# A change to a kernel

A Trainium2 kernel in Tile. Each change is traced through the code before it is run; then its result is given, and at the end why.

## The inputs

From the reference program:

~~~python
kernel_name = 'mk_xattn_ffn_d2_seqx_r4_0a30f8'
~~~

The reference program's inputs, by name, type and shape:

~~~text
x: float32 [16, 112, 256]
ctx_1024: float32 [16, 375, 256]
mask_BxS_bk1: bool [16, 112]
L0_xattn_Wq: float32 [256, 1024]
L0_xattn_Wk: float32 [256, 1024]
L0_xattn_Wv: float32 [256, 1024]
L0_xattn_Wo: float32 [1024, 256]
L0_xattn_bo: float32 [256]
L0_ffn_gate_w: float32 [2, 256]
L0_ffn_w1: float32 [2, 256, 1024]
L0_ffn_b1: float32 [2, 1024]
L0_ffn_w2: float32 [2, 1024, 256]
L0_ffn_b2: float32 [2, 256]
L0_ffn_sw1: float32 [256, 1024]
L0_ffn_sb1: float32 [1024]
L0_ffn_sw2: float32 [1024, 256]
L0_ffn_sb2: float32 [256]
L1_ffn_weight_int8: int8 [256, 256]
L1_ffn_weight_scale: float32 [256, 1]
L1_ffn_bias: float32 [256]
~~~

## The kernel

This version passes the check below.

~~~python
from collections import deque
from contextlib import ExitStack
import concourse.bass as bass
import concourse.tile as tile
from concourse import bass_isa, mybir
from concourse._compat import with_exitstack
from concourse.masks import make_identity
F32 = mybir.dt.float32
I32 = mybir.dt.int32
BF16 = mybir.dt.bfloat16
I8 = mybir.dt.int8
U8 = mybir.dt.uint8
AF = mybir.ActivationFunctionType
ALU = mybir.AluOpType
AX = mybir.AxisListType
PSUM = bass.MemoryType.PSUM
P = 128
B, S, D = 16, 112, 256
SK = 375
KC, NKC = 125, 3
H, DH = 16, 64
INNER = H * DH
HID = 1024
DC = D // P
MC = INNER // P
FC = HID // P
GB = 2
NG = B // GB
GT = GB * S
EPS_LN = 1e-5
EPS_Q = 1e-5
NEG_BIG = 1e9
QSCALE = DH ** -0.5
ESCALE = D ** -0.5
ROUND = 1.5 * 2.0**23
UN = 4
UD = INNER // UN
WARM = 4
RSQRT_SEED = 0x5F3759DF
@with_exitstack
def tile_kernel(
    ctx: ExitStack,
    tc: tile.TileContext,
    x,
    ctx_in,
    mask_t,
    wq,
    wk,
    wv,
    wo,
    bo,
    gate_wt,
    w1,
    b1_t,
    w2,
    b2_t,
    sw1,
    sb1_t,
    sw2,
    sb2_t,
    wi8_t,
    wscale,
    bias,
    out,
):
    nc = tc.nc
    ctx.enter_context(tc.manual_schedule())
    wpool = ctx.enter_context(tc.tile_pool(name="weights", bufs=1))
    const = ctx.enter_context(tc.tile_pool(name="const", bufs=1))
    ctxp = ctx.enter_context(tc.tile_pool(name="ctx", bufs=5))
    tmp = ctx.enter_context(tc.tile_pool(name="tmp", bufs=2))
    small = ctx.enter_context(tc.tile_pool(name="small", bufs=4))
    first_att = ExitStack()
    awpool = first_att.enter_context(tc.tile_pool(name="att_weights", bufs=1))
    act = first_att.enter_context(tc.tile_pool(name="act", bufs=2))
    ps_sc = ctx.enter_context(tc.tile_pool(name="ps_sc", bufs=2, space=PSUM))
    ps_pp = ctx.enter_context(tc.tile_pool(name="ps_pp", bufs=1, space=PSUM))
    ps_gen = ctx.enter_context(tc.tile_pool(name="ps_gen", bufs=3, space=PSUM))
    def gen(name):
        return ps_gen.tile([P, 512], F32, tag="gen", name=name)
    def turned(name):
        return ps_pp.tile([P, 512], F32, tag="pp", name=name)
    xall = const.tile([S, B, D], F32, tag="x", name="x")
    xs = [xall[:, b, :] for b in range(B)]
    ctx_nat = {}
    def load_ctx(b, again=False):
        t = ctxp.tile([KC, NKC, D], F32, tag="ctx_nat", name=f"ctx{b}_{int(again)}", bufs=3)
        nc.sync.dma_start(out=t, in_=ctx_in[b].rearrange("(c p) d -> p c d", p=KC))
        ctx_nat[b] = t
    def weight(src, name, dma, parts=1, pool=wpool):
        rows, cols = src.shape
        t = pool.tile([P, rows // P, cols], F32, tag=name, name=name)
        view = src.rearrange("(c p) n -> p c n", p=P)
        step = cols // parts
        for i in range(parts):
            sl = slice(i * step, (i + 1) * step)
            dma.dma_start(out=t[:, :, sl], in_=view[:, :, sl])
        return t
    t = ctxp.tile([KC, NKC, D], F32, tag="ctx_nat", name="ctx0_0", bufs=3)
    view = ctx_in[0].rearrange("(c p) d -> p c d", p=KC)
    nc.scalar.dma_start(out=t[:S], in_=view[:S])
    nc.sync.dma_start(out=xall[:, 0:2, :], in_=x[0:2].rearrange("b s d -> s b d"))
    nc.sync.dma_start(out=t[S:], in_=view[S:])
    ctx_nat[0] = t
    ones = const.tile([1, P], F32, tag="ones", name="ones")
    nc.vector.memset(ones, 1.0)
    nc.scalar.activation(ones[:, 0:1], ones[:, 1:2], AF.Identity)
    first_w = {
        n: awpool.tile([P, DC, INNER], F32, tag=n, name=n) for n in ("wk", "wq", "wv")
    }
    for k in range(UN):
        sl = slice(k * UD, (k + 1) * UD)
        for n, src, dma in (("wk", wk, nc.sync), ("wq", wq, nc.scalar), ("wv", wv, nc.sync)):
            dma.dma_start(
                out=first_w[n][:, :, sl], in_=src.rearrange("(c p) n -> p c n", p=P)[:, :, sl]
            )
        if k == 1:
            load_ctx(1)
    wk_sb, wq_sb, wv_sb = (first_w[n] for n in ("wk", "wq", "wv"))
    nc.sync.dma_start(out=xall[:, 2:4, :], in_=x[2:4].rearrange("b s d -> s b d"))
    wo_sb = weight(wo, "wo", nc.sync, 1, awpool)
    nc.sync.dma_start(out=xall[:, 4:, :], in_=x[4:].rearrange("b s d -> s b d"))
    sw1_sb = weight(sw1, "sw1", nc.sync)
    sw2_sb = weight(sw2, "sw2", nc.sync)
    w1_sb = [None, None]
    w2_sb = [None, None]
    for e in (1, 0):
        w1_sb[e] = weight(w1[e], f"w1_{e}", nc.sync)
        w2_sb[e] = weight(w2[e], f"w2_{e}", nc.sync)
    idle = tmp.tile([P, SK], F32, tag="e", name="idle", bufs=2)
    nc.vector.memset(idle, 0.0)
    pi = gen("pi")
    for _ in range(WARM):
        nc.tensor.matmul(pi[:, :SK], idle[:, :P], idle, start=True, stop=True)
    ident = const.tile([P, P], F32, tag="ident", name="ident")
    make_identity(nc, ident)
    def row_to_all(src, name):
        t = const.tile([S, D], F32, tag=name, name=name)
        nc.gpsimd.dma_start(out=t, in_=src.partition_broadcast(S))
        return t
    def small_const(src, name, dtype=F32):
        t = const.tile(list(src.shape), dtype, tag=name, name=name)
        nc.gpsimd.dma_start(out=t, in_=src)
        return t
    bo_bc = row_to_all(bo, "bo")
    gw_sb = small_const(gate_wt, "gate")
    b1_sb = small_const(b1_t, "b1")
    sb1_sb = small_const(sb1_t, "sb1")
    b2_sb = small_const(b2_t, "b2")
    sb2_sb = small_const(sb2_t, "sb2")
    mask_sb = small_const(mask_t, "mask", I32)
    ws_bc = row_to_all(wscale, "wscale")
    bias_bc = row_to_all(bias, "bias")
    wi8_sb = tmp.tile([P, DC, D // 4], I32, tag="m1", name="wi8")
    nc.gpsimd.dma_start(out=wi8_sb, in_=wi8_t.rearrange("(c p) n -> p c n", p=P))
    b2sum = const.tile([P, DC], F32, tag="b2sum", name="b2sum")
    negb = const.tile([S, B], F32, tag="negb", name="negb")
    wi_sb = const.tile([P, DC, D], BF16, tag="wi", name="wi")
    def late_constants():
        nc.vector.tensor_tensor(b2sum, b2_sb[:, 0, :], b2_sb[:, 1, :], ALU.add)
        nc.vector.tensor_tensor(b2sum, b2sum, sb2_sb, ALU.add)
        nc.vector.tensor_scalar(negb, mask_sb.bitcast(U8), 1.0, NEG_BIG, ALU.subtract, ALU.mult)
        nc.vector.tensor_copy(wi_sb, wi8_sb.bitcast(I8))
    waiting = deque()
    def pump(count):
        while waiting and count:
            waiting.popleft()()
            count -= 1
    def later(f):
        waiting.append(f)
    def finish(key):
        while key in open_chains:
            waiting.popleft()()
    open_chains = set()
    def chain(key, steps):
        open_chains.add(key)
        steps = list(steps)
        for f in steps[:-1]:
            later(f)
        def end():
            steps[-1]()
            open_chains.discard(key)
        later(end)
    def rsqrt(v, y, n, name):
        t = small.tile([S, n], F32, tag=f"rs_t{n}", name=f"t_{name}")
        w = small.tile([S, n], F32, tag=f"rs_w{n}", name=f"w_{name}")
        steps = [
            lambda: nc.vector.tensor_scalar(
                y.bitcast(I32), v.bitcast(I32), 1, None, ALU.logical_shift_right
            ),
            lambda: nc.vector.tensor_scalar(
                y.bitcast(I32), y.bitcast(I32), -1.0, float(RSQRT_SEED), ALU.mult, ALU.add
            ),
            lambda: nc.vector.tensor_scalar(w, v, -0.5, None, ALU.mult),
        ]
        for _ in range(3):
            if n == 1:
                steps.append(lambda: nc.vector.scalar_tensor_tensor(t, y, w, y, ALU.mult, ALU.mult))
            else:
                steps.append(lambda: nc.vector.tensor_tensor(t, y, y, ALU.mult))
                steps.append(lambda: nc.vector.tensor_tensor(t, t, w, ALU.mult))
            steps.append(
                lambda: nc.vector.scalar_tensor_tensor(y, t, 1.5, y, ALU.add, ALU.mult)
            )
        return steps
    normed = {}
    def norm(bs, name):
        n = len(bs)
        mv = small.tile([S, n, 2], F32, tag=f"mv{n}", name=f"mv_{name}_{bs[0]}")
        v = small.tile([S, n], F32, tag=f"var{n}", name=f"var_{name}_{bs[0]}")
        y = small.tile([S, n], F32, tag=f"rs_y{n}", name=f"y_{name}_{bs[0]}")
        steps = []
        for i, b in enumerate(bs):
            st = small.tile([S, 6], F32, tag="bn", name=f"bn_{name}_{b}")
            steps.append(lambda st=st, b=b: nc.vector.bn_stats(st, xs[b]))
            steps.append(lambda st=st, i=i: nc.vector.bn_aggr(mv[:, i, :], st))
        steps.append(
            lambda: nc.vector.tensor_scalar(v, mv[:, :, 1], EPS_LN, None, ALU.add)
        )
        steps += rsqrt(v, y, n, f"{name}_{bs[0]}")
        def rows(b, i):
            xn = tmp.tile([S, D], F32, tag="xn", name=f"xn_{name}_{b}", bufs=4)
            nc.vector.tensor_scalar(
                xn, xs[b], mv[:, i, 0:1], y[:, i : i + 1], ALU.subtract, ALU.mult
            )
            normed[name, b] = xn
        return steps + [lambda b=b, i=i: rows(b, i) for i, b in enumerate(bs)]
    def transposed(dst, src, name):
        pt = gen(f"pt_{name}")
        for c in range(DC):
            nc.tensor.transpose(
                pt[:, c * S : (c + 1) * S], src[:, c * P : (c + 1) * P], ident[:S, :S]
            )
        nc.scalar.copy(dst, pt[:, : DC * S].rearrange("p (c s) -> p c s", c=DC))
    ctxT, kT, vv, qT, xT0 = {}, {}, {}, {}, {}
    def ctxT_part(b, dc):
        if dc == 0:
            ctxT[b] = ctxp.tile([P, DC, SK], F32, tag="ctxT", name=f"ctxT{b}")
        pt = gen(f"pc_{b}_{dc}")
        for c in range(NKC):
            nc.tensor.transpose(
                pt[:, c * KC : (c + 1) * KC],
                ctx_nat[b][:, c, dc * P : (dc + 1) * P],
                ident[:KC, :KC],
            )
        if b == 0:
            nc.scalar.copy(ctxT[b][:, dc, :], pt[:, :SK])
        else:
            nc.vector.tensor_copy(ctxT[b][:, dc, :], pt[:, :SK])
    def make_kT(b, m, on_act):
        pk = gen(f"pk_{b}_{m}")
        for dc in range(DC):
            nc.tensor.matmul(
                pk[:, :SK],
                wk_sb[:, dc, m * P : (m + 1) * P],
                ctxT[b][:, dc, :],
                start=(dc == 0),
                stop=(dc == DC - 1),
            )
        t = act.tile([P, SK], F32, tag="kT", name=f"kT_{b}_{m}", bufs=2)
        if on_act:
            nc.scalar.copy(t, pk[:, :SK])
        else:
            nc.vector.tensor_copy(t, pk[:, :SK])
        kT[b, m] = t
    def make_v(b, k, cs):
        if cs[0] == 0:
            vv[b, k] = act.tile([KC, NKC, UD], F32, tag="v", name=f"v_{b}_{k}", bufs=1)
        pv = gen(f"pv_{b}_{k}_{cs[0]}")
        for n, c in enumerate(cs):
            for dc in range(DC):
                nc.tensor.matmul(
                    pv[:KC, n * UD : (n + 1) * UD],
                    ctxT[b][:, dc, c * KC : (c + 1) * KC],
                    wv_sb[:, dc, k * UD : (k + 1) * UD],
                    start=(dc == 0),
                    stop=(dc == DC - 1),
                )
        n = len(cs)
        nc.vector.tensor_copy(
            vv[b, k][:, cs[0] : cs[0] + n, :],
            pv[:KC, : n * UD].rearrange("p (c n) -> p c n", c=n),
        )
    def q_norm(g, at_once=False):
        bs = list(range(g * GB, (g + 1) * GB))
        steps = norm(bs, "l0")
        steps.append(
            lambda: [nc.gpsimd.tensor_tensor(xs[b], xs[b], bo_bc, ALU.add) for b in bs]
        )
        chain(("l0", g), steps)
        if at_once:
            finish(("l0", g))
    def q_turn(g, i):
        finish(("l0", g))
        if i == 0:
            xT0[g] = act.tile([P, DC, GT], F32, tag="xT0", name=f"xT0_{g}", bufs=1)
        transposed(
            xT0[g][:, :, i * S : (i + 1) * S], normed["l0", g * GB + i], f"x0_{g}_{i}"
        )
    def make_q(g, m):
        pq = gen(f"pq_{g}_{m}")
        for dc in range(DC):
            nc.tensor.matmul(
                pq[:, :GT],
                wq_sb[:, dc, m * P : (m + 1) * P],
                xT0[g][:, dc, :],
                start=(dc == 0),
                stop=(dc == DC - 1),
            )
        t = act.tile([P, GT], F32, tag="qT", name=f"qT_{g}_{m}", bufs=MC + 2)
        if m % 2:
            nc.vector.tensor_scalar(t, pq[:, :GT], QSCALE, None, ALU.mult)
        else:
            nc.scalar.mul(t, pq[:, :GT], QSCALE)
        qT[g, m] = t
    probs, pTs, oT = {}, {}, {}
    soft = {}
    def scores(u):
        b, k = divmod(u, UN)
        g, i = divmod(b, GB)
        for j2 in range(2):
            m = 2 * k + j2
            sc = ps_sc.tile([P, 2, 512], F32, tag="sc", name=f"sc_{b}_{m}")
            for j in range(2):
                r = slice(j * DH, (j + 1) * DH)
                nc.tensor.matmul(
                    sc[:S, j, :SK],
                    qT[g, m][r, i * S : (i + 1) * S],
                    kT[b, m][r, :],
                    start=True,
                    stop=True,
                )
            nmax = small.tile([S, 2], F32, tag="nmax", name=f"nmax_{b}_{m}")
            nc.vector.tensor_reduce(nmax, sc[:S, :, :SK], AX.X, ALU.max, negate=True)
            soft[u, j2] = (sc, nmax)
        probs[u] = []
    def exps(u, j2):
        sc, nmax = soft.pop((u, j2))
        den = small.tile([S, 2], F32, tag="den", name=f"den_{u}_{j2}")
        for j in range(2):
            p = act.tile([S, SK], F32, tag="p", name=f"p_{u}_{j2}_{j}", bufs=8)
            nc.scalar.activation(
                p, sc[:S, j, :SK], AF.Exp, bias=nmax[:, j : j + 1], accum_out=den[:, j : j + 1]
            )
            probs[u].append(p)
        soft[u, j2] = den
    def divide(u, j2):
        den = soft.pop((u, j2))
        rden = small.tile([S, 2], F32, tag="rden", name=f"rden_{u}_{j2}")
        nc.vector.reciprocal(rden, den)
        for j in range(2):
            p = probs[u][2 * j2 + j]
            nc.gpsimd.tensor_scalar(p, p, rden[:, j : j + 1], None, ALU.mult)
    def probs_T(p, name, on_act, pool, tag, bufs):
        pt = turned(f"pp_{name}")
        for c in range(NKC):
            nc.tensor.transpose(
                pt[:KC, c * S : (c + 1) * S], p[:, c * KC : (c + 1) * KC], ident[:S, :S]
            )
        t = pool.tile([KC, NKC * S], F32, tag=tag, name=f"pT_{name}", bufs=bufs)
        if on_act:
            nc.scalar.copy(t, pt[:KC, : NKC * S])
        else:
            nc.vector.tensor_copy(t, pt[:KC, : NKC * S])
        return t
    def unit_T(u, h):
        b, k = divmod(u, UN)
        pTs[u, h] = probs_T(probs[u][h], f"{b}_{k}_{h}", h >= 1, act, "pT", 4)
    def weighted(u):
        b, k = divmod(u, UN)
        if k == 0:
            oT[b] = act.tile([P, MC, S], F32, tag="oT", name=f"oT_{b}", bufs=1)
        pa = gen(f"pa_{b}_{k}")
        for j2 in range(2):
            for c in range(NKC):
                for j in range(2):
                    h = 2 * j2 + j
                    nc.tensor.matmul(
                        pa[j * DH : (j + 1) * DH, j2 * S : (j2 + 1) * S],
                        vv[b, k][:, c, h * DH : (h + 1) * DH],
                        pTs[u, h][:, c * S : (c + 1) * S],
                        start=(c == 0),
                        stop=(c == NKC - 1),
                    )
        nc.vector.tensor_copy(
            oT[b][:, 2 * k : 2 * k + 2, :],
            pa[:, : 2 * S].rearrange("p (c s) -> p c s", c=2),
        )
    ffn_in, masked = {}, {}
    def attention_out(b):
        po = gen(f"po_{b}")
        for m in range(MC):
            nc.tensor.matmul(
                po[:S, :D], oT[b][:, m, :], wo_sb[:, m, :], start=(m == 0), stop=(m == MC - 1)
            )
        nc.vector.tensor_tensor(xs[b], po[:S, :D], xs[b], ALU.add)
        chain(("l1", b), norm([b], "l1"))
    def ffn_turn(b):
        g, i = divmod(b, GB)
        if i == 0:
            ffn_in[g] = [
                tmp.tile([P, DC, GT], F32, tag=f"ffn_x{k}", name=f"ffn_x{k}_{g}") for k in range(2)
            ]
        finish(("l1", b))
        transposed(ffn_in[g][0][:, :, i * S : (i + 1) * S], normed["l1", b], f"x1_{b}")
    def gate(b):
        g, i = divmod(b, GB)
        xT, m1T = ffn_in[g]
        sl = slice(i * S, (i + 1) * S)
        pg = gen(f"pg_{b}")
        for dc in range(DC):
            nc.tensor.matmul(
                pg[:S, :2], xT[:, dc, sl], gw_sb[:, dc, :], start=(dc == 0), stop=(dc == DC - 1)
            )
        gs = small.tile([S, 2], F32, tag="gs", name=f"gs_{b}")
        nc.vector.tensor_copy(gs, pg[:S, :2])
        second = small.tile([S, 1], F32, tag="second", name=f"second_{b}")
        nc.vector.tensor_tensor(second, gs[:, 1:2], gs[:, 0:1], ALU.is_gt)
        m1 = tmp.tile([S, D], F32, tag="m1", name=f"m1_{b}")
        nc.gpsimd.tensor_scalar(m1, normed["l1", b], second, None, ALU.mult)
        masked[b] = m1
    def ffn_turn_masked(b):
        g, i = divmod(b, GB)
        transposed(ffn_in[g][1][:, :, i * S : (i + 1) * S], masked[b], f"m1_{b}")
    class Experts:
        def __init__(self, g):
            self.g, self.n, self.before = g, 0, None
            self.acc = None
            xT, m1T = ffn_in[g]
            self.steps = []
            for k, (src, wa, ba, wb) in enumerate(
                (
                    (xT, sw1_sb, sb1_sb, sw2_sb),
                    (m1T, w1_sb[1], b1_sb[:, 1, :], w2_sb[1]),
                    (xT, w1_sb[0], b1_sb[:, 0, :], w2_sb[0]),
                )
            ):
                self.steps += [(k, f, src, wa, ba, wb) for f in range(FC)]
        def second_layer(self, n, hT):
            _, f, _, _, _, wb = self.steps[n]
            for dc in range(DC):
                nc.tensor.matmul(
                    self.acc[:, dc, :GT],
                    wb[:, f, dc * P : (dc + 1) * P],
                    hT,
                    start=(n == 0),
                    stop=(n == len(self.steps) - 1),
                )
        def run(self, count):
            g = self.g
            if self.acc is None:
                self.acc = ps_sc.tile([P, 2, 512], F32, tag="sc", name=f"acc_{g}")
            for _ in range(count):
                n = self.n
                if n == len(self.steps):
                    return
                k, f, src, wa, ba, wb = self.steps[n]
                if k == 2 and f == 0:
                    xT, m1T = ffn_in[g]
                    nc.gpsimd.tensor_tensor(xT, xT, m1T, ALU.subtract)
                ph = gen(f"ph_{g}_{n}")
                for dc in range(DC):
                    nc.tensor.matmul(
                        ph[:, :GT],
                        wa[:, dc, f * P : (f + 1) * P],
                        src[:, dc, :],
                        start=(dc == 0),
                        stop=(dc == DC - 1),
                    )
                hT = tmp.tile([P, GT], F32, tag="hT", name=f"hT_{g}_{n}", bufs=3)
                if n % 2:
                    nc.vector.tensor_scalar(hT, ph[:, :GT], ba[:, f : f + 1], 0.0, ALU.add, ALU.max)
                else:
                    nc.scalar.activation(hT, ph[:, :GT], AF.Relu, bias=ba[:, f : f + 1])
                pump(1 + n % 2)
                if self.before is not None:
                    self.second_layer(n - 1, self.before)
                self.before = hT
                self.n += 1
        def end(self):
            g = self.g
            self.second_layer(len(self.steps) - 1, self.before)
            yT = []
            for dc in range(DC):
                t = tmp.tile([P, GT], F32, tag="yT", name=f"yT_{g}_{dc}")
                nc.scalar.activation(t, self.acc[:, dc, :GT], AF.Identity, bias=b2sum[:, dc : dc + 1])
                yT.append(t)
            self.yT = yT
        def add(self):
            g, yT = self.g, self.yT
            for i in range(GB):
                b = g * GB + i
                py = gen(f"py_{b}")
                for dc in range(DC):
                    nc.tensor.transpose(
                        py[:S, dc * P : (dc + 1) * P], yT[dc][:, i * S : (i + 1) * S], ident
                    )
                nc.vector.tensor_tensor(xs[b], py[:S, :D], xs[b], ALU.add)
            for i in range(GB):
                chain(("l2", g * GB + i), norm([g * GB + i], "l2"))
    xT2, es, rdens, aT = {}, {}, {}, {}
    def second_1(b):
        xT2[b] = tmp.tile([P, DC, S], F32, tag="xT2", name=f"xT2_{b}")
        finish(("l2", b))
        transposed(xT2[b], normed["l2", b], f"x2_{b}")
    def second_2(b):
        pe = gen(f"pe_{b}")
        for dc in range(DC):
            nc.tensor.matmul(
                pe[:S, :SK], xT2[b][:, dc, :], ctxT[b][:, dc, :], start=(dc == 0), stop=(dc == DC - 1)
            )
        e = tmp.tile([S, SK], F32, tag="e", name=f"e_{b}", bufs=2)
        nc.vector.tensor_scalar(e, pe[:S, :SK], ESCALE, negb[:, b : b + 1], ALU.mult, ALU.add)
        nmax = small.tile([S, 1], F32, tag="nmax2", name=f"nmax2_{b}")
        nc.vector.tensor_reduce(nmax, e, AX.X, ALU.max, negate=True)
        den = small.tile([S, 1], F32, tag="den2", name=f"den2_{b}")
        nc.scalar.activation(e, e, AF.Exp, bias=nmax, accum_out=den)
        rdens[b] = den
        es[b] = e
    def second_3(b):
        aT[b] = probs_T(es[b], f"l2_{b}", b % 2 == 0, tmp, "aT", 2)
    def second_4(b):
        pa = gen(f"pa2_{b}")
        for c in range(NKC):
            nc.tensor.matmul(
                pa[:S, :D],
                aT[b][:, c * S : (c + 1) * S],
                ctx_nat[b][:, c, :],
                start=(c == 0),
                stop=(c == NKC - 1),
            )
        rden = small.tile([S, 1], F32, tag="rden2", name=f"rden2_{b}")
        nc.vector.reciprocal(rden, rdens[b])
        nc.vector.scalar_tensor_tensor(xs[b], pa[:S, :D], rden, xs[b], ALU.mult, ALU.add)
    amax = const.tile([S, B], F32, tag="amax", name="amax")
    x3T = const.tile([P, B, DC, S], F32, tag="x3T", name="x3T")
    def third_norm(bs):
        chain(("l3", bs[0]), norm(bs, "l3"))
    def third(bs):
        finish(("l3", bs[0]))
        for b in bs:
            transposed(x3T[:, b, :, :], normed["l3", b], f"x3_{b}")
        for b in bs:
            nc.vector.tensor_reduce(
                amax[:, b : b + 1], normed["l3", b], AX.X, ALU.max, apply_absolute_value=True
            )
            nc.gpsimd.tensor_tensor(xs[b], xs[b], bias_bc, ALU.add)
    NU = B * UN
    extra = [[] for _ in range(NU + 8)]
    middle = [[] for _ in range(NU + 8)]
    def at(u, f, *a):
        extra[u].append((f, a))
    def mid(u, f, *a):
        middle[u].append((f, a))
    for b in range(B):
        u0 = b * UN
        if b + 1 < B:
            at(u0, ctxT_part, b + 1, 0)
            at(u0 + 1, ctxT_part, b + 1, 1)
        if b + 2 < B:
            at(u0 + 2, load_ctx, b + 2)
        at(u0 + UN + 1, attention_out, b)
        at(u0 + UN + 2, ffn_turn, b)
        mid(u0 + UN + 3, gate, b)
        if b % GB < GB - 1:
            at(u0 + UN + 3, ffn_turn_masked, b)
    GU = GB * UN
    for g in range(NG - 1):
        at(g * GU + 2, q_norm, g + 1)
        for i in range(GB):
            mid(g * GU + 4, q_turn, g + 1, i)
        for k in range(UN):
            for m in (2 * k, 2 * k + 1):
                at((g + 1) * GU - UN + k, make_q, g + 1, m)
    for k in range(1, UN):
        for m in (2 * k, 2 * k + 1):
            mid(k - 1, make_q, 0, m)
    at(1, late_constants)
    experts = {}
    def block(g):
        experts[g] = Experts(g)
        experts[g].run(4)
        ffn_turn_masked(g * GB + GB - 1)
        experts[g].run(len(experts[g].steps))
        experts[g].end()
    def experts_add(g):
        experts[g].add()
    for g in range(NG - 2):
        u = (g + 1) * GU + UN - 1
        at(u, block, g)
        for i in range(GB):
            at(u, load_ctx, g * GB + i, True)
        mid(u + 1, experts_add, g)
        for i in range(GB):
            b = g * GB + i
            mid(u + 2 + i, second_1, b)
            at(u + 2 + i, second_2, b)
            mid(u + 3 + i, second_3, b)
            at(u + 3 + i, second_4, b)
            at(u + 3 + i, third_norm, [b])
            mid(u + 5 + i, third, [b])
    q_norm(0, True)
    for dc in range(DC):
        ctxT_part(0, dc)
    make_kT(0, 0, True)
    make_kT(0, 1, True)
    for i in range(GB):
        q_turn(0, i)
    for m in range(2):
        make_q(0, m)
    blocks = {(g + 1) * GU + UN - 1 for g in range(NG - 2)}
    def unit(u, work=None):
        nb, nk = divmod(u + 1, UN)
        vb, vk = divmod(u - 1, UN)
        has_s = u < NU
        has_k = u + 1 < NU
        has_p = 0 <= u - 1 < NU
        has_w = u >= 2 and u - 2 < NU
        after_block = u - 1 in blocks
        if has_w and after_block:
            weighted(u - 2)
        if has_s:
            scores(u)
            exps(u, 0)
            exps(u, 1)
        if has_w and not after_block:
            weighted(u - 2)
        pump(3)
        if has_k:
            make_kT(nb, 2 * nk, False)
        if has_p:
            unit_T(u - 1, 0)
        if has_s:
            divide(u, 0)
        pump(3)
        if has_p:
            make_v(vb, vk, (0, 1))
            unit_T(u - 1, 1)
        pump(5)
        for f, a in middle[u]:
            f(*a)
        if has_s:
            divide(u, 1)
        if work:
            work()
        pump(4)
        if has_k:
            make_kT(nb, 2 * nk + 1, True)
        if has_p:
            unit_T(u - 1, 2)
            make_v(vb, vk, (2,))
        pump(4)
        if has_p and u in blocks:
            unit_T(u - 1, 3)
        for f, a in extra[u]:
            f(*a)
            pump(2)
        if has_p and u not in blocks:
            unit_T(u - 1, 3)
    g6, g7 = NG - 2, NG - 1
    for i in range(GB):
        at(NU - 3, load_ctx, g6 * GB + i, True)
    for u in range(NU):
        unit(u)
    first = Experts(g6)
    first.run(2)
    ffn_turn_masked(g6 * GB + GB - 1)
    for u in range(NU, NU + UN):
        unit(u, lambda: first.run(3))
        first.run(3)
    first.end()
    for i in range(GB):
        load_ctx(g7 * GB + i, True)
    first_att.close()
    fin = ctx.enter_context(tc.tile_pool(name="final", bufs=1))
    last = Experts(g7)
    last.run(1)
    first.add()
    last.run(3)
    ffn_turn_masked(B - 1)
    b0, b1 = g6 * GB, g7 * GB
    work = [
        lambda: second_1(b0),
        lambda: (second_2(b0), second_1(b0 + 1)),
        lambda: second_3(b0),
        lambda: (second_4(b0), second_2(b0 + 1)),
        lambda: (second_3(b0 + 1), third_norm([b0])),
        lambda: second_4(b0 + 1),
        lambda: (third([b0]), third_norm([b0 + 1])),
        lambda: None,
        lambda: third([b0 + 1]),
    ]
    for f in work:
        last.run(2)
        f()
    last.run(len(last.steps))
    last.end()
    last.add()
    pump(len(waiting))
    for f in (second_1, second_2, second_3, second_4):
        for i in range(GB):
            f(b1 + i)
    third_norm([b1, b1 + 1])
    third([b1, b1 + 1])
    amax1 = const.tile([S, 1], F32, tag="amax1", name="amax1")
    nc.vector.tensor_reduce(amax1, amax, AX.X, ALU.max)
    pm = gen("pm")
    nc.tensor.transpose(pm[:1, :S], amax1, ident[:S, :S])
    top = const.tile([1, 1], F32, tag="top", name="top")
    nc.vector.tensor_reduce(top, pm[:1, :S], AX.X, ALU.max)
    pb = gen("pb")
    nc.tensor.matmul(pb[:, :1], ones, top, start=True, stop=True)
    xscale = const.tile([P, 1], F32, tag="xscale", name="xscale")
    nc.vector.tensor_scalar(xscale, pb[:, :1], 1.0 / 127.0, EPS_Q, ALU.mult, ALU.max)
    rscale = const.tile([P, 1], F32, tag="rscale", name="rscale")
    nc.vector.reciprocal(rscale, xscale)
    wsx = fin.tile([S, 2, D], F32, tag="wsx", name="wsx")
    for j in range(2):
        nc.gpsimd.tensor_scalar(wsx[:, j, :], ws_bc, xscale[:S, :], None, ALU.mult)
    pfs = {}
    def quantized(pair):
        t = x3T[:, 2 * pair : 2 * pair + 2, :, :]
        nc.vector.tensor_scalar(t, t, rscale, ROUND, ALU.mult, ALU.add)
        xi = fin.tile([P, 2, DC, S], BF16, tag="xi", name=f"xi_{pair}", bufs=3)
        nc.scalar.add(xi, t, -ROUND)
        pf = gen(f"pf_{pair}")
        for j in range(2):
            for c in range(DC):
                nc.tensor.matmul(
                    pf[:S, j * D : (j + 1) * D],
                    xi[:, j, c, :],
                    wi_sb[:, c, :],
                    start=(c == 0),
                    stop=(c == DC - 1),
                )
        pfs[pair] = pf
    def stored(pair):
        y = fin.tile([S, 2, D], F32, tag="y", name=f"y_{pair}", bufs=3)
        nc.vector.tensor_tensor(
            y, pfs[pair][:S, : 2 * D].rearrange("p (j d) -> p j d", j=2), wsx, ALU.mult
        )
        nc.gpsimd.tensor_tensor(y, y, xall[:, 2 * pair : 2 * pair + 2, :], ALU.add)
        nc.sync.dma_start(
            out=out[2 * pair : 2 * pair + 2].rearrange("b s d -> s b d"), in_=y
        )
    for pair in range(B // 2 + 1):
        if pair < B // 2:
            quantized(pair)
        if pair > 0:
            stored(pair - 1)
def kernel(**inputs):
    import numpy as np
    import concourse.bacc as bacc
    from concourse.bass_utils import run_bass_kernel_spmd
    def columns(a, lead):
        a = a.reshape(*lead, -1, P)
        return np.moveaxis(a, -1, 0)
    a = {k: np.asarray(v) for k, v in inputs.items()}
    laid = {
        "x": a["x"],
        "ctx": a["ctx_1024"],
        "mask_t": a["mask_BxS_bk1"].T,
        "wq": a["L0_xattn_Wq"],
        "wk": a["L0_xattn_Wk"],
        "wv": a["L0_xattn_Wv"],
        "wo": a["L0_xattn_Wo"],
        "bo": a["L0_xattn_bo"],
        "gate_wt": columns(a["L0_ffn_gate_w"], (2,)).transpose(0, 2, 1),
        "w1": a["L0_ffn_w1"],
        "b1_t": columns(a["L0_ffn_b1"], (2,)),
        "w2": a["L0_ffn_w2"],
        "b2_t": columns(a["L0_ffn_b2"], (2,)),
        "sw1": a["L0_ffn_sw1"],
        "sb1_t": columns(a["L0_ffn_sb1"], ()),
        "sw2": a["L0_ffn_sw2"],
        "sb2_t": columns(a["L0_ffn_sb2"], ()),
        "wi8_t": a["L1_ffn_weight_int8"].T,
        "wscale": a["L1_ffn_weight_scale"].reshape(-1),
        "bias": a["L1_ffn_bias"],
    }
    nc = bacc.Bacc("TRN2", target_bir_lowering=False, num_devices=1)
    arrays, args = {}, []
    for name, v in laid.items():
        v = np.ascontiguousarray(v)
        if v.dtype.itemsize == 1:
            v = v.view(np.int32)
        arrays[f"in_{name}"] = v
        args.append(
            nc.dram_tensor(f"in_{name}", v.shape, mybir.dt.from_np(v.dtype), kind="ExternalInput").ap()
        )
    out = nc.dram_tensor("out_0", (B, S, D), F32, kind="ExternalOutput").ap()
    with tile.TileContext(nc) as tc:
        tile_kernel(tc, *args, out)
    r = run_bass_kernel_spmd(nc, [arrays], core_ids=[0])
    return r.results[0]["out_0"]
~~~

## The check

Each version is built for the chip and then run in the instruction-level simulator with its race detector on. The run must end, and the outputs must be finite and agree with the reference within bounds. A version can fail by a data race, a semaphore race, a deadlock, NaN or inf, wrong values, a read of memory that it has not written, or a refusal by the build. The simulator fills memory that was never written with NaN and refuses most reads of bytes that still belong to an earlier tile. Tile gives a tile its slot at its first write; tiles of one tag take their slots in the order in which the code first writes them, while other ready work may be reordered; a deadlock over slots is found when the kernel is built.

## Change 1, to the kernel above

~~~diff
--- before.py
+++ after.py
@@ -35,6 +35,10 @@
 ROUND = 1.5 * 2.0**23
 UN = 4
 UD = INNER // UN
+UH = H // UN
+QB = S // 4
+KB = (SK + 31) // 32
+KP = (P, P, SK - 2 * P)
 WARM = 4
 RSQRT_SEED = 0x5F3759DF
 @with_exitstack
@@ -74,12 +78,9 @@
     awpool = first_att.enter_context(tc.tile_pool(name="att_weights", bufs=1))
     act = first_att.enter_context(tc.tile_pool(name="act", bufs=2))
     ps_sc = ctx.enter_context(tc.tile_pool(name="ps_sc", bufs=2, space=PSUM))
-    ps_pp = ctx.enter_context(tc.tile_pool(name="ps_pp", bufs=1, space=PSUM))
-    ps_gen = ctx.enter_context(tc.tile_pool(name="ps_gen", bufs=3, space=PSUM))
+    ps_gen = ctx.enter_context(tc.tile_pool(name="ps_gen", bufs=4, space=PSUM))
     def gen(name):
         return ps_gen.tile([P, 512], F32, tag="gen", name=name)
-    def turned(name):
-        return ps_pp.tile([P, 512], F32, tag="pp", name=name)
     xall = const.tile([S, B, D], F32, tag="x", name="x")
     xs = [xall[:, b, :] for b in range(B)]
     ctx_nat = {}
@@ -127,8 +128,18 @@
     for e in (1, 0):
         w1_sb[e] = weight(w1[e], f"w1_{e}", nc.sync)
         w2_sb[e] = weight(w2[e], f"w2_{e}", nc.sync)
-    idle = tmp.tile([P, SK], F32, tag="e", name="idle", bufs=2)
+    idle = tmp.tile([P, SK], F32, tag="e", name="idle", bufs=1)
     nc.vector.memset(idle, 0.0)
+    qT_places = [
+        act.tile([P, GB * P], F32, tag=f"qT{i}", name=f"qT{i}", bufs=1) for i in range(MC + 2)
+    ]
+    p_places = [
+        act.tile([P, KB * 32], F32, tag=f"p{i}", name=f"p{i}", bufs=1) for i in range(2 * UH - 1)
+    ]
+    for t in qT_places:
+        nc.vector.memset(t, 0.0)
+    for t in p_places:
+        nc.vector.memset(t[:, SK:], 0.0)
     pi = gen("pi")
     for _ in range(WARM):
         nc.tensor.matmul(pi[:, :SK], idle[:, :P], idle, start=True, stop=True)
@@ -151,7 +162,7 @@
     mask_sb = small_const(mask_t, "mask", I32)
     ws_bc = row_to_all(wscale, "wscale")
     bias_bc = row_to_all(bias, "bias")
-    wi8_sb = tmp.tile([P, DC, D // 4], I32, tag="m1", name="wi8")
+    wi8_sb = tmp.tile([P, DC, D // 4], I32, tag="m1", name="wi8", bufs=1)
     nc.gpsimd.dma_start(out=wi8_sb, in_=wi8_t.rearrange("(c p) n -> p c n", p=P))
     b2sum = const.tile([P, DC], F32, tag="b2sum", name="b2sum")
     negb = const.tile([S, B], F32, tag="negb", name="negb")
@@ -265,22 +276,24 @@
         kT[b, m] = t
     def make_v(b, k, cs):
         if cs[0] == 0:
-            vv[b, k] = act.tile([KC, NKC, UD], F32, tag="v", name=f"v_{b}_{k}", bufs=1)
+            vv[b, k] = act.tile([P, NKC, UD], F32, tag="v", name=f"v_{b}_{k}", bufs=1)
         pv = gen(f"pv_{b}_{k}_{cs[0]}")
         for n, c in enumerate(cs):
             for dc in range(DC):
                 nc.tensor.matmul(
-                    pv[:KC, n * UD : (n + 1) * UD],
-                    ctxT[b][:, dc, c * KC : (c + 1) * KC],
+                    pv[: KP[c], n * UD : (n + 1) * UD],
+                    ctxT[b][:, dc, c * P : c * P + KP[c]],
                     wv_sb[:, dc, k * UD : (k + 1) * UD],
                     start=(dc == 0),
                     stop=(dc == DC - 1),
                 )
-        n = len(cs)
-        nc.vector.tensor_copy(
-            vv[b, k][:, cs[0] : cs[0] + n, :],
-            pv[:KC, : n * UD].rearrange("p (c n) -> p c n", c=n),
-        )
+        n, kp = len(cs), KP[cs[0]]
+        to = vv[b, k][:kp, cs[0] : cs[0] + n, :]
+        of = pv[:kp, : n * UD].rearrange("p (c n) -> p c n", c=n)
+        if cs[0] == 0:
+            nc.scalar.copy(to, of)
+        else:
+            nc.vector.tensor_copy(to, of)
     def q_norm(g, at_once=False):
         bs = list(range(g * GB, (g + 1) * GB))
         steps = norm(bs, "l0")
@@ -307,11 +320,13 @@
                 start=(dc == 0),
                 stop=(dc == DC - 1),
             )
-        t = act.tile([P, GT], F32, tag="qT", name=f"qT_{g}_{m}", bufs=MC + 2)
+        t = qT_places[(g * MC + m) % len(qT_places)]
+        to = t.rearrange("p (a q) -> p a q", q=32)[:, :, :QB]
+        of = pq[:, :GT].rearrange("p (a q) -> p a q", q=QB)
         if m % 2:
-            nc.vector.tensor_scalar(t, pq[:, :GT], QSCALE, None, ALU.mult)
+            nc.vector.tensor_scalar(to, of, QSCALE, None, ALU.mult)
         else:
-            nc.scalar.mul(t, pq[:, :GT], QSCALE)
+            nc.scalar.mul(to, of, QSCALE)
         qT[g, m] = t
     probs, pTs, oT = {}, {}, {}
     soft = {}
@@ -324,35 +339,35 @@
             for j in range(2):
                 r = slice(j * DH, (j + 1) * DH)
                 nc.tensor.matmul(
-                    sc[:S, j, :SK],
-                    qT[g, m][r, i * S : (i + 1) * S],
+                    sc[:, j, :SK],
+                    qT[g, m][r, i * P : (i + 1) * P],
                     kT[b, m][r, :],
                     start=True,
                     stop=True,
                 )
-            nmax = small.tile([S, 2], F32, tag="nmax", name=f"nmax_{b}_{m}")
-            nc.vector.tensor_reduce(nmax, sc[:S, :, :SK], AX.X, ALU.max, negate=True)
+            nmax = small.tile([P, 2], F32, tag="nmax", name=f"nmax_{b}_{m}")
+            nc.vector.tensor_reduce(nmax, sc[:, :, :SK], AX.X, ALU.max, negate=True)
             soft[u, j2] = (sc, nmax)
         probs[u] = []
     def exps(u, j2):
         sc, nmax = soft.pop((u, j2))
-        den = small.tile([S, 2], F32, tag="den", name=f"den_{u}_{j2}")
+        den = small.tile([P, 2], F32, tag="den", name=f"den_{u}_{j2}")
         for j in range(2):
-            p = act.tile([S, SK], F32, tag="p", name=f"p_{u}_{j2}_{j}", bufs=8)
+            p = p_places[(u * UH + 2 * j2 + j) % len(p_places)]
             nc.scalar.activation(
-                p, sc[:S, j, :SK], AF.Exp, bias=nmax[:, j : j + 1], accum_out=den[:, j : j + 1]
+                p[:, :SK], sc[:, j, :SK], AF.Exp, bias=nmax[:, j : j + 1], accum_out=den[:, j : j + 1]
             )
             probs[u].append(p)
         soft[u, j2] = den
     def divide(u, j2):
         den = soft.pop((u, j2))
-        rden = small.tile([S, 2], F32, tag="rden", name=f"rden_{u}_{j2}")
+        rden = small.tile([P, 2], F32, tag="rden", name=f"rden_{u}_{j2}")
         nc.vector.reciprocal(rden, den)
         for j in range(2):
-            p = probs[u][2 * j2 + j]
+            p = probs[u][2 * j2 + j][:, :SK]
             nc.gpsimd.tensor_scalar(p, p, rden[:, j : j + 1], None, ALU.mult)
     def probs_T(p, name, on_act, pool, tag, bufs):
-        pt = turned(f"pp_{name}")
+        pt = gen(f"pp_{name}")
         for c in range(NKC):
             nc.tensor.transpose(
                 pt[:KC, c * S : (c + 1) * S], p[:, c * KC : (c + 1) * KC], ident[:S, :S]
@@ -363,22 +378,40 @@
         else:
             nc.vector.tensor_copy(t, pt[:KC, : NKC * S])
         return t
+    blocked = {}
     def unit_T(u, h):
-        b, k = divmod(u, UN)
-        pTs[u, h] = probs_T(probs[u][h], f"{b}_{k}_{h}", h >= 1, act, "pT", 4)
+        if h == 0:
+            blocked[u] = act.tile([P, KB, UH * 32], F32, tag="blk", name=f"blk_{u}", bufs=1)
+        nc.vector.transpose(
+            blocked[u][:, :, h * 32 : (h + 1) * 32],
+            probs[u][h].rearrange("p (n k) -> p n k", k=32),
+        )
+    def unit_move(u):
+        pT = act.tile([P, NKC, 4, UH * 32], F32, tag="pT", name=f"pT_{u}")
+        of = blocked.pop(u).rearrange("p (c m) q -> p c m q", m=4)
+        for shift in range(4):
+            for i in range(4):
+                m = (i + shift) % 4
+                nc.sync.dma_start(
+                    out=pT[m * 32 : (m + 1) * 32, :, i, :], in_=of[i * 32 : (i + 1) * 32, :, m, :]
+                )
+        pTs[u] = pT
     def weighted(u):
         b, k = divmod(u, UN)
         if k == 0:
             oT[b] = act.tile([P, MC, S], F32, tag="oT", name=f"oT_{b}", bufs=1)
         pa = gen(f"pa_{b}_{k}")
+        pT = pTs.pop(u)
         for j2 in range(2):
             for c in range(NKC):
                 for j in range(2):
                     h = 2 * j2 + j
                     nc.tensor.matmul(
-                        pa[j * DH : (j + 1) * DH, j2 * S : (j2 + 1) * S],
-                        vv[b, k][:, c, h * DH : (h + 1) * DH],
-                        pTs[u, h][:, c * S : (c + 1) * S],
+                        pa[j * DH : (j + 1) * DH, j2 * S : (j2 + 1) * S].rearrange(
+                            "p (i q) -> p i q", q=QB
+                        ),
+                        vv[b, k][: KP[c], c, h * DH : (h + 1) * DH],
+                        pT[: KP[c], c, :, h * 32 : h * 32 + QB],
                         start=(c == 0),
                         stop=(c == NKC - 1),
                     )
@@ -386,7 +419,7 @@
             oT[b][:, 2 * k : 2 * k + 2, :],
             pa[:, : 2 * S].rearrange("p (c s) -> p c s", c=2),
         )
-    ffn_in, masked = {}, {}
+    ffn_in, masked, fin = {}, {}, []
     def attention_out(b):
         po = gen(f"po_{b}")
         for m in range(MC):
@@ -397,9 +430,15 @@
         chain(("l1", b), norm([b], "l1"))
     def ffn_turn(b):
         g, i = divmod(b, GB)
-        if i == 0:
+        if i == 0 and g == NG - 1:
             ffn_in[g] = [
-                tmp.tile([P, DC, GT], F32, tag=f"ffn_x{k}", name=f"ffn_x{k}_{g}") for k in range(2)
+                fin[0].tile([P, DC, GT], F32, tag=f"ffn_x{k}", name=f"ffn_x{k}_{g}")
+                for k in range(2)
+            ]
+        elif i == 0:
+            ffn_in[g] = [
+                tmp.tile([P, DC, GT], F32, tag=f"ffn_x{k}", name=f"ffn_x{k}_{g}", bufs=1)
+                for k in range(2)
             ]
         finish(("l1", b))
         transposed(ffn_in[g][0][:, :, i * S : (i + 1) * S], normed["l1", b], f"x1_{b}")
@@ -416,7 +455,7 @@
         nc.vector.tensor_copy(gs, pg[:S, :2])
         second = small.tile([S, 1], F32, tag="second", name=f"second_{b}")
         nc.vector.tensor_tensor(second, gs[:, 1:2], gs[:, 0:1], ALU.is_gt)
-        m1 = tmp.tile([S, D], F32, tag="m1", name=f"m1_{b}")
+        m1 = tmp.tile([S, D], F32, tag="m1", name=f"m1_{b}", bufs=1)
         nc.gpsimd.tensor_scalar(m1, normed["l1", b], second, None, ALU.mult)
         masked[b] = m1
     def ffn_turn_masked(b):
@@ -467,7 +506,7 @@
                         start=(dc == 0),
                         stop=(dc == DC - 1),
                     )
-                hT = tmp.tile([P, GT], F32, tag="hT", name=f"hT_{g}_{n}", bufs=3)
+                hT = tmp.tile([P, GT], F32, tag="hT", name=f"hT_{g}_{n}", bufs=2)
                 if n % 2:
                     nc.vector.tensor_scalar(hT, ph[:, :GT], ba[:, f : f + 1], 0.0, ALU.add, ALU.max)
                 else:
@@ -500,7 +539,7 @@
                 chain(("l2", g * GB + i), norm([g * GB + i], "l2"))
     xT2, es, rdens, aT = {}, {}, {}, {}
     def second_1(b):
-        xT2[b] = tmp.tile([P, DC, S], F32, tag="xT2", name=f"xT2_{b}")
+        xT2[b] = tmp.tile([P, DC, S], F32, tag="xT2", name=f"xT2_{b}", bufs=1)
         finish(("l2", b))
         transposed(xT2[b], normed["l2", b], f"x2_{b}")
     def second_2(b):
@@ -509,7 +548,7 @@
             nc.tensor.matmul(
                 pe[:S, :SK], xT2[b][:, dc, :], ctxT[b][:, dc, :], start=(dc == 0), stop=(dc == DC - 1)
             )
-        e = tmp.tile([S, SK], F32, tag="e", name=f"e_{b}", bufs=2)
+        e = tmp.tile([S, SK], F32, tag="e", name=f"e_{b}", bufs=1)
         nc.vector.tensor_scalar(e, pe[:S, :SK], ESCALE, negb[:, b : b + 1], ALU.mult, ALU.add)
         nmax = small.tile([S, 1], F32, tag="nmax2", name=f"nmax2_{b}")
         nc.vector.tensor_reduce(nmax, e, AX.X, ALU.max, negate=True)
@@ -518,7 +557,7 @@
         rdens[b] = den
         es[b] = e
     def second_3(b):
-        aT[b] = probs_T(es[b], f"l2_{b}", b % 2 == 0, tmp, "aT", 2)
+        aT[b] = probs_T(es[b], f"l2_{b}", b % 2 == 0, tmp, "aT", 1)
     def second_4(b):
         pa = gen(f"pa2_{b}")
         for c in range(NKC):
@@ -559,11 +598,13 @@
             at(u0 + 1, ctxT_part, b + 1, 1)
         if b + 2 < B:
             at(u0 + 2, load_ctx, b + 2)
-        at(u0 + UN + 1, attention_out, b)
-        at(u0 + UN + 2, ffn_turn, b)
-        mid(u0 + UN + 3, gate, b)
+        at(u0 + UN + 2, attention_out, b)
+        if b >= B - GB:
+            continue
+        at(u0 + UN + 3, ffn_turn, b)
+        mid(u0 + UN + 4, gate, b)
         if b % GB < GB - 1:
-            at(u0 + UN + 3, ffn_turn_masked, b)
+            at(u0 + UN + 4, ffn_turn_masked, b)
     GU = GB * UN
     for g in range(NG - 1):
         at(g * GU + 2, q_norm, g + 1)
@@ -586,7 +627,7 @@
     def experts_add(g):
         experts[g].add()
     for g in range(NG - 2):
-        u = (g + 1) * GU + UN - 1
+        u = (g + 1) * GU + UN
         at(u, block, g)
         for i in range(GB):
             at(u, load_ctx, g * GB + i, True)
@@ -608,35 +649,40 @@
         q_turn(0, i)
     for m in range(2):
         make_q(0, m)
-    blocks = {(g + 1) * GU + UN - 1 for g in range(NG - 2)}
+    blocks = {(g + 1) * GU + UN for g in range(NG - 2)}
     def unit(u, work=None):
         nb, nk = divmod(u + 1, UN)
-        vb, vk = divmod(u - 1, UN)
+        vb, vk = divmod(u - 2, UN)
         has_s = u < NU
         has_k = u + 1 < NU
-        has_p = 0 <= u - 1 < NU
-        has_w = u >= 2 and u - 2 < NU
+        has_t = 0 <= u - 1 < NU
+        has_v = 0 <= u - 2 < NU
+        has_w = 0 <= u - 3 < NU
         after_block = u - 1 in blocks
         if has_w and after_block:
-            weighted(u - 2)
+            weighted(u - 3)
+        if has_t:
+            unit_T(u - 1, 0)
+            unit_T(u - 1, 1)
         if has_s:
             scores(u)
             exps(u, 0)
             exps(u, 1)
         if has_w and not after_block:
-            weighted(u - 2)
+            weighted(u - 3)
+        if has_t:
+            unit_T(u - 1, 2)
+            unit_T(u - 1, 3)
+            unit_move(u - 1)
         pump(3)
         if has_k:
-            make_kT(nb, 2 * nk, False)
-        if has_p:
-            unit_T(u - 1, 0)
+            make_kT(nb, 2 * nk, True)
         if has_s:
             divide(u, 0)
         pump(3)
-        if has_p:
+        if has_v:
             make_v(vb, vk, (0, 1))
-            unit_T(u - 1, 1)
-        pump(5)
+        pump(4)
         for f, a in middle[u]:
             f(*a)
         if has_s:
@@ -646,17 +692,12 @@
         pump(4)
         if has_k:
             make_kT(nb, 2 * nk + 1, True)
-        if has_p:
-            unit_T(u - 1, 2)
+        if has_v:
             make_v(vb, vk, (2,))
         pump(4)
-        if has_p and u in blocks:
-            unit_T(u - 1, 3)
         for f, a in extra[u]:
             f(*a)
             pump(2)
-        if has_p and u not in blocks:
-            unit_T(u - 1, 3)
     g6, g7 = NG - 2, NG - 1
     for i in range(GB):
         at(NU - 3, load_ctx, g6 * GB + i, True)
@@ -665,19 +706,28 @@
     first = Experts(g6)
     first.run(2)
     ffn_turn_masked(g6 * GB + GB - 1)
-    for u in range(NU, NU + UN):
-        unit(u, lambda: first.run(3))
+    for u in range(NU, NU + 3):
+        unit(u, lambda: first.run(2))
+        first.run(2)
+    first_att.close()
+    fin.append(ctx.enter_context(tc.tile_pool(name="final", bufs=1)))
+    for b in range(B - GB, B):
         first.run(3)
+        ffn_turn(b)
+    first.run(2)
+    gate(B - 2)
+    first.run(1)
+    gate(B - 1)
+    ffn_turn_masked(B - 2)
+    first.run(1)
+    ffn_turn_masked(B - 1)
     first.end()
     for i in range(GB):
         load_ctx(g7 * GB + i, True)
-    first_att.close()
-    fin = ctx.enter_context(tc.tile_pool(name="final", bufs=1))
     last = Experts(g7)
     last.run(1)
     first.add()
-    last.run(3)
-    ffn_turn_masked(B - 1)
+    last.run(2)
     b0, b1 = g6 * GB, g7 * GB
     work = [
         lambda: second_1(b0),
@@ -714,14 +764,14 @@
     nc.vector.tensor_scalar(xscale, pb[:, :1], 1.0 / 127.0, EPS_Q, ALU.mult, ALU.max)
     rscale = const.tile([P, 1], F32, tag="rscale", name="rscale")
     nc.vector.reciprocal(rscale, xscale)
-    wsx = fin.tile([S, 2, D], F32, tag="wsx", name="wsx")
+    wsx = fin[0].tile([S, 2, D], F32, tag="wsx", name="wsx")
     for j in range(2):
         nc.gpsimd.tensor_scalar(wsx[:, j, :], ws_bc, xscale[:S, :], None, ALU.mult)
     pfs = {}
     def quantized(pair):
         t = x3T[:, 2 * pair : 2 * pair + 2, :, :]
         nc.vector.tensor_scalar(t, t, rscale, ROUND, ALU.mult, ALU.add)
-        xi = fin.tile([P, 2, DC, S], BF16, tag="xi", name=f"xi_{pair}", bufs=3)
+        xi = fin[0].tile([P, 2, DC, S], BF16, tag="xi", name=f"xi_{pair}", bufs=3)
         nc.scalar.add(xi, t, -ROUND)
         pf = gen(f"pf_{pair}")
         for j in range(2):
@@ -735,7 +785,7 @@
                 )
         pfs[pair] = pf
     def stored(pair):
-        y = fin.tile([S, 2, D], F32, tag="y", name=f"y_{pair}", bufs=3)
+        y = fin[0].tile([S, 2, D], F32, tag="y", name=f"y_{pair}", bufs=3)
         nc.vector.tensor_tensor(
             y, pfs[pair][:S, : 2 * D].rearrange("p (j d) -> p j d", j=2), wsx, ALU.mult
         )
~~~

### Trace

1. The diff, hunk by hunk.
- Constants: UH=4, QB=28, KB=12, KP=(128,128,119).
- PSUM: `ps_pp` goes; `ps_gen` has 4 slots.
- `idle`: tag `e` drops to one slot. Ten `qT_places` [128,256] and seven `p_places` [128,384] are made once; all of qT and p columns 375..383 are zeroed.
- `wi8`, m1, ffn_x, hT, xT2, e, aT lose a slot.
- `make_v`: key chunks 128/128/119. `make_q`: queries spread 28 per 32. `scores`, `exps`, `divide`: 128 rows.
- `unit_T`: DVE block transpose into `blk`; `unit_move`: 16 sync DMAs into `pT`; `weighted` reads `pT`.
- Schedule: attention_out, ffn_turn, gate and block move one unit later; weighted lags three units; the tail is rewritten, and `fin` becomes a list.

2. PSUM: ps_sc is 2 slots of 2 banks, ps_gen 4 of one, eight in all. Each `gen` tile is evacuated right after its matmuls.

3. SBUF bytes per partition, rounded to 32.
- weights 49152.
- const: 16384+14336+3072+1024+512+512 plus about 512 of small tiles = 36352.
- ctx: 3*3072+5*3008 = 24256.
- tmp: e 1504, m1 1024, xn 4096, ffn_x 3584, hT 1792, yT 1792, xT2 896, aT 1344 = 16032.
- small: 19 tags*4*32 = 2432. att_weights 32768.
- act: qT 10240, p 10752, kT 3008, v 3072, xT0 1792, blk 6144, pT 12288, oT 3584 = 50880.
The total is 211872. The Trainium skill's SBUF page gives 224 minus 16 KiB, about 208 KiB, so about 1,000 bytes remain. An eighth p tile (1536 B) would not fit.

4. Query layout. `to` is 8 groups of 32 cut to 28, and pq's 224 columns are 8*28. Batch i takes columns i*128.., groups 4i..4i+3, so query a*28+q sits at row a*32+q. Pad columns hold the memset zeros, so pad scores are 0 and their exp and sum are finite. `make_q` never writes the pads, so they stay zero on reuse.

5. qT reuse: index (g*8+m)%10. At unit 12, m=0,1 of group 2 take indices 16,17, that is places 6,7, last held by group 0's m=6,7, finished by unit 7. At k=1, m=2,3 take the places of group 1's m=0,1, last read by scores(12). Closed.

6. p reuse. exps(u) writes 4u..4u+3 mod 7, and u-1 held 4u-4..4u-1. The sole overlap is 4u+3 with (u-1, h=0). `unit_T(u-1, 0)` stands before `exps(u, 1)`, and the tile's accesses are tracked, so the write waits.

7. Is every byte of the transpose written? exps fills columns :375 on all 128 rows and the memset 375..383. Input and output are both [128,12,32] fp32 in SBUF, in multiples of 32, which the skill's VectorE page allows for 32x32 blocks. Quadrant i gives blk[i*32+k, n, h*32+q] = p[i*32+q, n*32+k]. With n=4c+m, the DMA puts it at pT[m*32+k, c, i, h*32+q], so row m*32+k of chunk c is key c*128+m*32+k. That is V's row in `ctxT[b][:, dc, c * P : c * P + KP[c]]`. Chunk 2 reads 119 rows: 256+119=375. The sixteen (i,m) pairs fill all of pT; partitions step in dim 0 only.

8. `weighted`: lhsT [K,64], rhs [K,4,28], output [64,4,28] in one bank. The two j groups open together write partitions 0..63 and 64..127, different quadrants, so neither first matmul clears the other's bits. h=2*j2+j matches the append order of probs.

9. Lags: unit 1 transposes and moves unit 0, unit 2 makes V(0), unit 3 runs weighted(0). v has one slot: `weighted(u - 3)` precedes `make_v(u-2)` in both branches. pT has two: in unit u, pT of u-3 is consumed before `unit_move(u - 1)`. blk has one: T(u-1,0) waits on move(u-2), whose pT slot was freed by weighted(u-4), already issued. No cycle. oT: batch b+1's first write is unit 4b+7; `attention_out` is extra 4b+6.

10. Sync queue: could a ctx load block unit_move for ever? The order is 0,1,2,3,4,0',1',5,6. 5 (unit 14) needs 4, read at 12 and 13; 6 (unit 18) needs 0', read by second_4(0) at 15; 3' (unit 20) needs 5, read at 16 and 17. All earlier. At the tail 15' needs 12', released by a later second_4; no moves follow and PE does not wait on that load first. The same wait stood before the change, in both cases met by another engine's queue. ctxT5 at unit 16 needs second_2(0), at 14.

11. Group 0's block at unit 12: gate(1) is mid 12, before it, and ffn_turn(1) is extra 11. ffn_x is rewritten at 15, after the block. xn with four slots runs L2,L2,L1e,L3,L3,L1o,L0,L0 per period: L0a needs L1e, read by gate mid 0; L2_1 needs L1o, read mid 4; L3_1 needs L2_0, read mid 6. All precede.

12. Tail counts: first runs 2+12+6+2+1+1=24, complete at end. The masked turn of 13 precedes n=16. Last weighted(63) and attention_out(15) are unit 66, before `first_att.close()`. ffn_in[7] then comes from fin, before Experts(g7).

13. m1 has one slot, yet `gate(B - 1)` precedes `ffn_turn_masked(B - 2)`. Does it deadlock? The GpSimd write of m1_15 waits for PE's transposes of m1_14. PE before those holds pg_15 and expert matmuls, none needing m1_15. The transposes run and the write follows.

14. The closing loop calls second_1(14), second_1(15) with one xT2 slot. ACT copy 15 waits on PE pe_14, which needs only copy 14. ACT exp14 follows. DVE's e_15 waits on pp_14's transposes, placed on PE after pe_15; pe_15 needs copy 15, already released by pe_14. exp15 then follows, then aT14 on ACT, pa2_14 on PE, and DVE's aT15, which waits on pa2_14. pp_15 precedes pa2_14 but needs only exp15. The four gen slots come free by copy14, copy15, ts e14, ts e15. Each edge points forward; no cycle.

15. hT with two slots: hT_{n+1} needs second_layer(n-1), issued in trip n. In steady units e and aT are read by second_3 and second_4 before the next batch's write; in mid 12, wi8's slot was freed by late_constants at unit 1.

16. Weighing. No fault was found. The riskiest new access is the read of pT after transpose and move; `out=pT[m * 32 : (m + 1) * 32, :, i, :]` with matching `of[..., m, :]` closes it. The remaining doubts are the margin of about 1,000 bytes and the out-of-order single-slot reuses in the tail. The forecast is a pass.

Verdict before the run: it passes the check (chance of passing: 73 in 100).

### Result

The version passed the check. It also gave the right result on a Trainium2 chip.

## Why change 1 passed

A near version deadlocked:

~~~text
DeadlockException: Deadlock detected!
Tile ffn_x0_7_8780 (needed by I-8785, InstTensorCopy from kernel.py::245) is waiting for a slot of tag 'ffn_x0' of pool 'tmp' (bufs=1); all of that tag's slots are held by ffn_x0_6_7944.
If the tiles on a line above must be live at the same time, raise bufs= for their tag or give some of them another tag.
  line 826, in kernel: with tile.TileContext(nc) as tc:
~~~

From that version to this one (the hunks that bear on the fault; 4 others are left out):

~~~diff
--- before.py
+++ after.py
@@ -419,5 +420,5 @@
             pa[:, : 2 * S].rearrange("p (c s) -> p c s", c=2),
         )
-    ffn_in, masked = {}, {}
+    ffn_in, masked, fin = {}, {}, []
     def attention_out(b):
         po = gen(f"po_{b}")
@@ -430,5 +431,10 @@
     def ffn_turn(b):
         g, i = divmod(b, GB)
-        if i == 0:
+        if i == 0 and g == NG - 1:
+            ffn_in[g] = [
+                fin[0].tile([P, DC, GT], F32, tag=f"ffn_x{k}", name=f"ffn_x{k}_{g}")
+                for k in range(2)
+            ]
+        elif i == 0:
             ffn_in[g] = [
                 tmp.tile([P, DC, GT], F32, tag=f"ffn_x{k}", name=f"ffn_x{k}_{g}", bufs=1)
@@ -594,4 +600,6 @@
             at(u0 + 2, load_ctx, b + 2)
         at(u0 + UN + 2, attention_out, b)
+        if b >= B - GB:
+            continue
         at(u0 + UN + 3, ffn_turn, b)
         mid(u0 + UN + 4, gate, b)
@@ -699,18 +707,26 @@
     first.run(2)
     ffn_turn_masked(g6 * GB + GB - 1)
-    for u in range(NU, NU + UN + 1):
+    for u in range(NU, NU + 3):
         unit(u, lambda: first.run(2))
         first.run(2)
-    first.run(len(first.steps))
+    first_att.close()
+    fin.append(ctx.enter_context(tc.tile_pool(name="final", bufs=1)))
+    for b in range(B - GB, B):
+        first.run(3)
+        ffn_turn(b)
+    first.run(2)
+    gate(B - 2)
+    first.run(1)
+    gate(B - 1)
+    ffn_turn_masked(B - 2)
+    first.run(1)
+    ffn_turn_masked(B - 1)
     first.end()
     for i in range(GB):
         load_ctx(g7 * GB + i, True)
-    first_att.close()
-    fin = ctx.enter_context(tc.tile_pool(name="final", bufs=1))
     last = Experts(g7)
     last.run(1)
     first.add()
-    last.run(3)
-    ffn_turn_masked(B - 1)
+    last.run(2)
     b0, b1 = g6 * GB, g7 * GB
     work = [
~~~

The easiest place to break was the single-slot `ffn_x0` tag. Group 6 is outside `range(NG - 2)`, so no block serves it in the unit loop; its experts start only at `first = Experts(g6)`, after unit 63. In the near version `at(u0 + UN + 3, ffn_turn, b)` placed `ffn_turn(14)` at unit 63. Its first write to `ffn_x0_7` needed the slot of `ffn_x0_6`, whose remaining readers are those later expert steps (matmuls and the GpSimd subtract). The message names exactly these two tiles and a copy, likely the one in `transposed`. That copy goes to ScalarE, and the even expert steps' Relu is issued behind it, so the readers that would free the slot likely could not finish.

This version skips the turn by `if b >= B - GB: continue`. It later calls `ffn_turn(b)` after `first_att.close()`, with the tile taken from `fin[0].tile(...)`, so it no longer competes with `ffn_x0_6`, which is still being read. The kernel before the change kept two `ffn_x` slots by the pool default, which protected the same overlap.

The deciding rule comes from the message and the code: a tile waits while all of its tag's slots are held; with one slot, that is until the one holder is released. The deadlock gave no program to run; this version ran correctly on a chip.

The trace in hindsight. Step 12 decided it in part: it counts 24 expert steps and sees that "ffn_in[7] then comes from fin", but never says that one `tmp` slot would have deadlocked against group 6. Steps 13 and 14 tested the tail's other single slots soundly.

False, step 2: "Each `gen` tile is evacuated right after its matmuls." `pi` is never read, and each `pf` is read by `stored` only after the next pair's `quantized`, except the last; four slots still suffice.

False, step 15: "in mid 12, wi8's slot was freed". The first m1 write is `gate(0)`, in mid 8; `late_constants` at unit 1 still precedes it.

The byte total 211872 recounts. The pass settles the margin of about 1,000 bytes and the tail reuses.

To carry over. When a tag is cut to one slot, find for each tile the last reader of the one before it in program order, first for the final groups, whose readers may run outside the regular loop schedule.
